# A change to a kernel

A Trainium2 kernel in raw Bass. Each change is traced through the code before it is run; then its result is given, and at the end why.

## The inputs

From the reference program:

~~~python
kernel_name = 'mk_flamingo_gated_d1_seqx_r4_0db451'
~~~

The reference program's inputs, by name, type and shape:

~~~text
x: float32 [4, 1024, 256]
ctx_1024: float32 [4, 77, 256]
itok_BxS_0_511: int32 [4, 1024]
g_xattn: float32 [1]
g_ffn: float32 [1]
L0_xattn_Wq: float32 [256, 256]
L0_xattn_Wkv: float32 [512, 256]
L0_xattn_Wo: float32 [256, 256]
L0_ffn_W_in: float32 [256, 1024]
L0_ffn_b_in: float32 [1024]
L0_ffn_W_out: float32 [1024, 256]
L0_ffn_b_out: float32 [256]
~~~

## The kernel

This version passes the check below. Parts that the changes do not touch are left out, as marked.

~~~python
from contextlib import ExitStack
import concourse.bass as bass
from concourse import mybir
P = 128
ALU = mybir.AluOpType
ACT = mybir.ActivationFunctionType
AX = mybir.AxisListType
F32 = mybir.dt.float32
F16 = mybir.dt.float16
# ... lines 10 to 16 stand in the diff
A_LEVELS = 32767.0
NEG = -3.4028234663852886e38
POW2_BITS = 0x7F800000
HALF_TOP = 16384.0
def flamingo_kernel(nc, x, ctx_kv, seg, g_xattn, g_ffn, w_q, w_kv, w_o, w_in, b_in, w_out, b_out, out):
    NB, LQ, D = x.shape
# ... lines 23 to 27 left out
    C = D // P
    FC = F // P
    TB = LQ // P
    NT = NB * TB
    NP = NT // 2
    NG = NT // 4
    GT = 4 * P
    SCALE = float(HD) ** -0.5
    with ExitStack() as ctx:
        def sem(name):
            return ctx.enter_context(nc.semaphore(name))
        base = (nc.sbuf_base + 63) // 64 * 64
        size = {F32: 4, I32: 4, F16: 2, BF16: 2, I16: 2}
        class Region:
            def __init__(self, start, length):
                self.at, self.end = start, start + length
            def put(self, name, shape, dt):
                n = size[dt]
                for d in shape[1:]:
                    n *= d
                off = (self.at + 31) // 32 * 32
                self.at = off + n
                assert self.at <= self.end, (name, self.at - self.end)
                return nc.alloc_sbuf_tensor_at(name, shape, dt, offset=off)
        HID = FC * GT * 4 * NG
# ... lines 53 to 65 stand in the diff
        win8 = keep_r.put("win8", [P, C, F], F16)
        wout8 = keep_r.put("wout8", [P, FC, D], F16)
        ident = keep_r.put("ident", [P, P], F32)
        ident16 = keep_r.put("ident16", [P, P], F16)
        neg = keep_r.put("neg", [P, NT, KW], F32)
# ... lines 71 to 76 left out
        amax_wout = keep_r.put("amax_wout", [P, FC], F32)
        sc_win = keep_r.put("sc_win", [P, FC], F32)
        sc_wout = keep_r.put("sc_wout", [P, FC], F32)
        rel_wout = keep_r.put("rel_wout", [P, FC], F32)
        top_wout = keep_r.put("top_wout", [P, 3], F32)
# ... lines 82 to 90 stand in the diff
        woT = a_r.put("woT", [P, C, D], F32)
        def pair(name, shape, dt=F32):
            return [a_r.put(f"{name}{i}", shape, dt) for i in range(2)]
        xT, q = pair("xT", [P, C, 2 * P]), pair("q", [P, 2, D])
        prod, vsel = pair("prod", [P, KW, D]), pair("vsel", [P, KW, D])
        o, oT, xn2 = pair("o", [P, 2, D]), pair("oT", [P, C, 2 * P]), pair("xn2", [P, 2, D])
# ... lines 97 to 101 left out
        mv, ve, rstd, nbias = pair("mv", [P, 2, 2]), pair("ve", [P, 2]), pair("rstd", [P, 2]), pair("nbias", [P, 2])
# ... lines 103 to 112 left out
        wout_ld = pre2_r.put("wout_ld", [P, FC, D], F32)
        w_i16 = pre2_r.put("w_i16", [P, FC, D], I16)
        win_f16 = pre2_r.put("win_f16", [P, FC, D], F16)
        seg_t = keep_r.put("seg_t", [P, NT], I32)
        seg_f = keep_r.put("seg_f", [P, NT], F32)
        jo = keep_r.put("jo", [U, KW], F32)
        kvp = keep_r.put("kvp", [U, 4, NB], F32)
# ... lines 120 to 126 stand in the diff
        y = [c_r.put(f"y{i}", [P, 4, D], F32) for i in range(2)]
        bank01 = ctx.enter_context(nc.psum_tensor("bank01", [P, 1024], F32))
        bank23 = ctx.enter_context(nc.psum_tensor("bank23", [P, 1024], F32))
        bank45 = ctx.enter_context(nc.psum_tensor("bank45", [P, 1024], F32))
        bank67 = ctx.enter_context(nc.psum_tensor("bank67", [P, 1024], F32))
        wide = [bank01, bank23, bank45, bank67]
        ps_k, ps_v = bank01, bank23
        ps_t, ps_q = bank45[:, 0:512], bank45[:, 512:1024]
        ps_o, ps_y = bank67[:, 0:512], bank67[:, 512:1024]
        s_x = [sem(f"x_loaded{b}") for b in range(NB)]
        s_ctx, s_wkv, s_segb, s_segt = sem("ctx_loaded"), sem("wkv_loaded"), [sem(f"segb_loaded{b}") for b in range(NB)], sem("segt_loaded")
        s_wq, s_wo, s_win, s_wout = sem("wq_loaded"), sem("wo_loaded"), sem("win_loaded"), sem("wout_loaded")
        s_small, s_gate = sem("bin_loaded"), sem("gates_bout_loaded")
        s_ident0, s_ident, s_jo = sem("ident_zeroed"), sem("ident_ready"), sem("jo_ready")
        s_const = sem("consts_ready")
# ... lines 142 to 144 left out
        s_wqTp, s_wqT, s_woTp, s_woT = sem("wqT_in_psum"), sem("wqT_ready"), sem("woT_in_psum"), sem("woT_ready")
# ... lines 146 to 148 left out
        s_wout8, s_rel = sem("wout8_ready"), sem("wout_row_ratio")
# ... lines 150 to 153 left out
        s_mv, s_ve, s_rstd, s_nb = sem("mean_var_ready"), sem("var_eps_ready"), sem("rstd_ready"), sem("norm_bias_ready")
        s_wqc = sem("wq_centred")
        s_xTp, s_xT = sem("xT_in_psum"), sem("xT_ready")
        s_qp, s_q = sem("q_in_psum"), sem("q_ready")
        s_kp, s_prod, s_red = sem("k_in_psum"), sem("qk_products"), sem("scores_summed")
        s_masked, s_smax, s_shift = sem("scores_masked"), sem("score_max"), sem("scores_shifted")
        s_exp, s_ssum, s_srec, s_p = sem("exp_ready"), sem("exp_sum"), sem("exp_sum_inv"), sem("probs_ready")
        s_vp, s_vc2 = sem("v_in_psum"), sem("v_copied")
        s_pv, s_pv2, s_o = sem("pv_products"), sem("pv_halves"), sem("o_tile_ready")
        s_oTp, s_oT, s_yp, s_x1 = sem("oT_in_psum"), sem("oT_ready"), sem("attn_out_in_psum"), sem("x1_ready")
# ... lines 164 to 180 stand in the diff
        out_d = out.rearrange("b (p t) d -> b p t d", p=P)
        kv_ap = [((bank23, bank67)[b // 2], b % 2 * 512) for b in range(NB)]
        ON_ACT = (3, FC - 1)
        BIN_AT = NB * U
        def by_dve(f):
            return f - sum(a < f for a in ON_ACT)
        def first(u, n):
            return not isinstance(u, int) or u >= n
        block = ctx.enter_context(nc.Block())
        @block.sync
        def _(sp):
            sp.dma_start(ctx_ld[0:LKV, :, :], ctx_kv.rearrange("b j d -> j b d")).then_inc(s_ctx, 16)
            sp.dma_start(wkv_ld[:], w_kv.rearrange("(c p) d -> p c d", p=P)).then_inc(s_wkv, 16)
            sp.dma_start(xres[:, 0:TB, :], x_d[0]).then_inc(s_x[0], 16)
            sp.dma_start(wo_ld[:], w_o.rearrange("(c p) d -> p c d", p=P)).then_inc(s_wo, 16)
            sp.dma_start(win_ld[:], w_in.rearrange("(c p) f -> p c f", p=P)).then_inc(s_win, 16)
            for b in range(1, NB):
                sp.dma_start(seg_i[:, b * LQ:(b + 1) * LQ], seg[b].partition_broadcast(U)).then_inc(s_segb[b], 16)
# ... lines 199 to 209 stand in the diff
        @block.gpsimd
# ... lines 211 to 216 stand in the diff
            for m in (ident, ident16):
                pool.affine_select(out=m[:], in_=m[:], compare_op=ALU.not_equal, fill=1.0, base=0,
                                   pattern=[[-1, P]], channel_multiplier=1).then_inc(s_ident, 1)
            pool.iota(jo[:], pattern=[[1, KW]], base=0, channel_multiplier=1,
                      allow_small_or_imprecise_dtypes=True).then_inc(s_jo, 1)
            def inv_std1(b):
                at = slice(b * TB, (b + 1) * TB)
                pool.wait_ge(s_mv1, b + 1)
                pool.tensor_tensor(ve1[:, at], mv1[:, at, 1], consts[:, 0:TB], ALU.add).then_inc(s_ve1, 1)
                pool.wait_ge(s_ve1, b + 1)
                pool.tensor_tensor(rstd1[:, at], ve1[:, at], consts[:, TB:2 * TB], ALU.pow).then_inc(s_rstd1, 1)
            def inv_std2(u, k):
                pool.wait_ge(s_mv, u + 1)
                if u >= 2:
                    pool.wait_ge(s_nb, u - 1)
                    pool.wait_ge(s_xn2, u - 1)
                pool.tensor_tensor(ve[k][:], mv[k][:, :, 1], consts[:, 0:2], ALU.add).then_inc(s_ve, 1)
                pool.wait_ge(s_ve, u + 1)
                pool.tensor_tensor(rstd[k][:], ve[k][:], consts[:, TB:TB + 2], ALU.pow).then_inc(s_rstd, 1)
            def weigh_v(u, k, t):
# ... lines 237 to 240 left out
                pool.tensor_tensor(v3, v3, pr[k][:, t].rearrange("p o h -> p (o h)").unsqueeze(2).broadcast_to([P, KW * H, HD]),
                                   ALU.mult).then_inc(s_pv, 1)
                pool.wait_ge(s_pv, n + 1)
                pool.tensor_tensor(vsel[t][:, 0:2, :], vsel[t][:, 0:2, :], vsel[t][:, 2:4, :], ALU.add).then_inc(s_pv2, 1)
# ... lines 245 to 247 left out
                pool.tensor_tensor(o[k][:, t, :], vsel[t][:, 0, :], vsel[t][:, 1, :], ALU.add).then_inc(s_o, 1)
            def step(i, k):
                if 4 <= i < NP + 4:
                    inv_std2(i - 4, k)
                if 2 <= i < NP + 2:
# ... lines 253 to 285 stand in the diff
            act.dma_start(bin_ld[:], b_in.rearrange("(c p) -> c p", p=P)).then_inc(s_small, 16)
            act.dma_start(wq_ld[:], w_q.rearrange("(c p) d -> p c d", p=P)).then_inc(s_wq, 16)
            act.dma_start(seg_i[:, 0:LQ], seg[0].partition_broadcast(U)).then_inc(s_segb[0], 16)
            act.dma_start(seg_t[:].rearrange("p (b t) -> p b t", b=NB), seg.rearrange("b (p t) -> p b t", p=P)).then_inc(s_segt, 16)
# ... lines 290 to 298 left out
            copy(ctxT[:], bank67[:].rearrange("p (c n) -> p c n", c=C)[:, :, 0:NB * U]).then_inc(s_ctxT, 1)
# ... lines 300 to 302 left out
            def kv_high(b):
                act.wait_ge(s_kvscale, b // 2 + 1)
                t, c0 = kv_ap[b]
                act.activation(kvtab[:, b, 0, :], t[0:U, c0:c0 + 2 * D], ACT.Copy, scale=kvp[:, 2, b:b + 1]).then_inc(s_kvhi, 1)
            def round_win(hf):
                act.wait_ge(s_winsc, hf + 1)
# ... lines 309 to 312 left out
                act.wait_ge(s_winq, 2 * hf + 1)
                fs = slice(hf * FC // 2, (hf + 1) * FC // 2)
                copy(win_f16[:, fs, :], w_i16[:, fs, :]).then_inc(s_winq, 1)
            def norm2(u, k):
                if first(u, 2):
# ... lines 318 to 324 stand in the diff
            def evac_oT(u, k):
                act.wait_ge(s_oTp, u + 1)
                if first(u, 2):
                    act.wait_ge(s_yp, u - 1)
                copy(oT[k][:].rearrange("p c n -> p (c n)"), ps_o).then_inc(s_oT, 1)
            def copy_v(u, t):
                n = 2 * u + t
                act.wait_ge(s_vp, n + 1)
                if first(n, 2):
                    act.wait_ge(s_o, n - 1)
                copy(vsel[t][:].rearrange("p o d -> p (o d)"), ps_v[:]).then_inc(s_vc2, 1)
            def exp(u, k):
                act.wait_ge(s_shift, u + 1)
                act.activation(e[k][:].rearrange("p t o h -> p (t o h)"), s[k][:].rearrange("p t o h -> p (t o h)"),
                               ACT.Exp, scale=SCALE).then_inc(s_exp, 1)
            def evac_xn2T(u, k):
                act.wait_ge(s_xn2Tp, u + 1)
                hold(u)
                copy(xn2T[:, u // 2, :, k * 2 * P:(k + 1) * 2 * P], ps_t.rearrange("p (c n) -> p c n", c=C)).then_inc(s_xn2T, 1)
# ... lines 344 to 348 left out
            def evac_q(u, k):
# ... lines 350 to 352 left out
                act.wait_ge(s_rstd1, u // (TB // 2) + 1)
                for t in range(2):
                    ins = act.activation(q[k][:, t, :], ps_q[:, t * D:(t + 1) * D], ACT.Copy,
                                         scale=rstd1[:, 2 * u + t:2 * u + t + 1])
                ins.then_inc(s_q, 1)
            def keep_win8(hf):
                act.wait_ge(s_w8p, hf + 1)
                copy(win8[:, :, hf * F // 2:(hf + 1) * F // 2],
# ... lines 361 to 368 stand in the diff
                if on(3):
                    evac_oT(i - 3, 1 - k)
                if on(2) and i < NP + 1:
                    copy_v(i - 2, 1)
                if on(0):
                    evac_xT(i, k)
                if on(4):
                    norm2(i - 4, k)
                if on(0):
                    evac_q(i, k)
            evac_xT(0, 0)
            act.wait_ge(s_woTp, 1)
            copy(woT[:].rearrange("p c d -> p (c d)"), ps_y).then_inc(s_woT, 1)
# ... lines 382 to 384 left out
            act.wait_ge(s_gate, 48)
            act.activation(tanhs[:], gates[:], ACT.Tanh).then_inc(s_tanh, 1)
# ... lines 387 to 398 stand in the diff
            act.activation(qx[:, 6:7], consts[:, 0:1], ACT.Gelu)
            def gelu(g, k):
                for f in range(FC):
# ... lines 402 to 404 left out
                    act.activation(hidden[:, g, f, :], bank, ACT.Gelu, bias=bin_[:, f:f + 1],
                                   scale=zscale[:, f:f + 1]).then_inc(s_h, 1)
            with act.Fori(0, NG) as g:
                gelu(g, 0)
            act.wait_ge(s_qhs, 2)
            act.wait_ge(s_rel, 1)
            def round_h(g, k):
                for m in range(FC // 2):
                    n = g * (FC // 2) + m
# ... lines 414 to 420 stand in the diff
                        act.wait_ge(s_hq, n + 1)
                        if first(g, 1):
                            if f == FC - 1:
                                act.wait_ge(s_acc, g * 4)
                            else:
                                act.wait_ge(s_hused, (g - 1) * (FC - 1) + f + 1)
                        act.activation(hhi[f][:], hq[m][:, 1, :], ACT.Copy,
                                       scale=rel_wout[:, f:f + 1]).then_inc(s_hhia, 1)
            def scale_out(g, k):
                if first(g, 2):
                    act.wait_ge(s_stored[k], 8 * g - 8 * k)
                for t in range(4):
# ... lines 433 to 438 stand in the diff
                scale_out(g - 1, 1 - g % 2)
            with act.Fori(2, NG // 2) as j:
# ... lines 441 to 447 stand in the diff
            pe.wait_ge(s_ctx, 32)
            for b in range(NB):
                for c in range(C):
                    mm = pe.transpose(bank67[:, c * 512 + b * U:c * 512 + (b + 1) * U], ctx_ld[:, b, c * P:(c + 1) * P],
                                      ident[0:U, 0:U])
# ... lines 453 to 460 left out
            def weight_T(dst, ld, landed, n, done):
# ... lines 462 to 465 left out
                mm.then_inc(done, 1)
            pe.wait_ge(s_ctxT, 2)
            pe.wait_ge(s_wkvT, 1)
            def project_kv(b):
                t, c0 = kv_ap[b]
                for c in range(C):
                    mm = pe.matmul(t[0:U, c0:c0 + 2 * D], ctxT[:, c, b * U:(b + 1) * U], wkvT[:, c, :],
                                   start=(c == 0), stop=(c == C - 1))
                mm.then_inc(s_kv, 1)
# ... lines 475 to 477 left out
            def transpose_o(u, k):
                if u < NP - 1:
                    pe.wait_ge(s_o, 2 * u + 2)
                else:
                    pe.wait_ge(s_o, 2 * u + 1)
                    pe.wait_ge(s_olast, 1)
                if first(u, 1):
                    pe.wait_ge(s_oT, u)
                for t in range(2):
                    for c in range(C):
                        mm = pe.transpose(ps_o[:, c * 2 * P + t * P:c * 2 * P + (t + 1) * P], o[k][:, t, c * P:(c + 1) * P], ident[:])
                mm.then_inc(s_oTp, 1)
# ... lines 490 to 503 left out
            def gather_v(u, t):
                n = 2 * u + t
                if first(n, 1):
                    pe.wait_ge(s_vc2, n)
                gather(ps_v, D, u, t, s_vp)
            def project(dst, src, w, done):
# ... lines 510 to 513 left out
                mm.then_inc(done, 1)
            def attn_out(u, k):
                pe.wait_ge(s_oT, u + 1)
                if first(u, 1):
                    pe.wait_ge(s_x1, u)
# ... lines 519 to 524 stand in the diff
                    pe.wait_ge(s_xT, u + 5)
                for t in range(2):
                    for c in range(C):
                        mm = pe.transpose(ps_t[:, c * 2 * P + t * P:c * 2 * P + (t + 1) * P], xn2[k][:, t, c * P:(c + 1) * P], ident[:])
                mm.then_inc(s_xn2Tp, 1)
            def transpose_x(u, k):
                pe.wait_ge(s_x[u // (TB // 2)], 16)
# ... lines 532 to 545 left out
            def step(i, k):
                on = lambda lag: lag <= i < NP + lag
                if on(2):
                    gather_v(i - 2, 0)
                if on(5):
                    transpose_xn2(i - 5, 1 - k)
                if on(3):
                    transpose_o(i - 3, 1 - k)
                if on(2):
                    gather_v(i - 2, 1)
                if on(1):
                    gather_k(i - 1, 1)
                if on(3):
                    attn_out(i - 3, 1 - k)
                if on(0):
                    transpose_x(i, k)
                    gather_k(i, 0)
                    queries(i, k)
# ... lines 564 to 569 left out
            def win_back(hf):
                pe.wait_ge(s_winq, 2 * hf + 2)
                w8p = bank67[:, hf * 512:(hf + 1) * 512].bitcast(F16).rearrange("p (c f) -> p c f", c=C)
                for f in range(FC // 2):
                    for c in range(C):
                        mm = pe.transpose(w8p[:, c, f * P:(f + 1) * P], win_f16[:, hf * (FC // 2) + f, c * P:(c + 1) * P], ident16[:])
                mm.then_inc(s_w8p, 1)
            transpose_x(0, 0)
# ... lines 578 to 611 stand in the diff
                    n = g * FC + f
                    if first(n, FC):
                        pe.wait_ge(s_h, g * FC + f - FC + 1)
                    bank = wide[f // 2 % 4][:, (f % 2) * 512:(f % 2) * 512 + GT]
# ... lines 616 to 621 stand in the diff
                    mm.then_inc(s_z, 1)
            expand(0, 0)
            expand(1, 1)
            with pe.Fori(1, NG // 2) as j:
# ... lines 626 to 631 stand in the diff
                    pe.wait_ge(s_ys, 4 * g - 4)
                for f in range(FC):
                    for r, part in enumerate((hhi, hlo)):
# ... lines 635 to 640 left out
                        for t in range(4):
# ... lines 642 to 644 left out
                            if f == FC - 1 and r == 1:
                                mm.then_inc(s_acc, 1)
# ... lines 647 to 654 left out
        def _(dve):
            chain = [0]
            def link(ins):
                chain[0] += 1
                ins.then_inc(s_vc, 1)
                dve.wait_ge(s_vc, chain[0])
# ... lines 661 to 674 left out
            def stats2(u, k):
                dve.wait_ge(s_x1, u + 1)
                for t in range(2):
                    ins = dve.bn_stats(bn2[k][:, t, :], xres[:, 2 * u + t, :])
                ins.then_inc(s_bn2, 1)
            def aggregate(u, k):
                dve.wait_ge(s_bn2, u + 1)
                if u >= 2:
                    dve.wait_ge(s_nb, u - 1)
                for t in range(2):
                    ins = dve.bn_aggr(mv[k][:, t, :], bn2[k][:, t, :])
                ins.then_inc(s_mv, 1)
            def norm_bias(u, k):
                dve.wait_ge(s_rstd, u + 1)
                if u >= 2:
                    dve.wait_ge(s_xn2, u - 1)
                for t in range(2):
                    ins = dve.tensor_scalar(nbias[k][:, t:t + 1], mv[k][:, t, 0:1], rstd[k][:, t:t + 1], -1.0, ALU.mult, ALU.mult)
                ins.then_inc(s_nb, 1)
# ... lines 694 to 711 left out
            def mask(u, k):
                s3 = s[k][:].rearrange("p t o h -> p (t o) h")
                dve.wait_ge(s_red, 2 * u + 2)
                dve.tensor_tensor(s3, s3, neg[:, bass.ds(2 * u, 2), :].rearrange("p t o -> p (t o)").unsqueeze(2)
                                  .broadcast_to([P, 2 * KW, H]), ALU.add).then_inc(s_masked, 1)
# ... lines 717 to 723 left out
            def exp_sum(u, k):
                dve.wait_ge(s_exp, u + 1)
                dve.tensor_reduce(ssum[k][:], e[k][:].rearrange("p t o h -> p t h o"), AX.X, ALU.add).then_inc(s_ssum, 1)
            def inv_sum(u, k):
                dve.wait_ge(s_ssum, u + 1)
                dve.reciprocal(srec[k][:], ssum[k][:]).then_inc(s_srec, 1)
            def probs(u, k):
                dve.wait_ge(s_srec, u + 1)
                if first(u, 2):
                    dve.wait_ge(s_pv, 2 * u - 2)
                dve.tensor_tensor(pr[k][:], e[k][:], srec[k][:].unsqueeze(2).broadcast_to([P, 2, KW, H]),
                                  ALU.mult).then_inc(s_p, 1)
            def weigh_last(u, k):
                dve.wait_ge(s_vp, 2 * NP)
                dve.wait_ge(s_p, NP)
                dve.tensor_tensor(prod[1][:].rearrange("p o (h d) -> p (o h) d", h=H), ps_v[:].rearrange("p (n d) -> p n d", d=HD),
                                  pr[k][:, 1].rearrange("p o h -> p (o h)").unsqueeze(2).broadcast_to([P, KW * H, HD]),
                                  ALU.mult).then_inc(s_lastpv, 1)
                dve.wait_ge(s_lastpv, 1)
                dve.wait_ge(s_oTp, u - 1)
                dve.tensor_reduce(o[k][:, 1, :], prod[1][:].rearrange("p o d -> p d o"), AX.X, ALU.add).then_inc(s_olast, 1)
            def residual(u, k):
                xv = xres[:, bass.ds(2 * u, 2), :].rearrange("p t d -> p (t d)")
                dve.wait_ge(s_yp, u + 1)
                hold(u)
                dve.scalar_tensor_tensor(out=xv, in0=ps_y, scalar=tanhs[:, 0:1], in1=xv, op0=ALU.mult,
                                         op1=ALU.add).then_inc(s_x1, 1)
            def largest(u, k):
                dve.wait_ge(s_xn2, u + 1)
                hold(u)
                dve.tensor_reduce(xmax[:, bass.ds(u, 1)], xn2[k][:].rearrange("p t d -> p (t d)"), AX.X, ALU.max,
                                  apply_absolute_value=True).then_inc(s_xmax, 1)
            def step(i, k):
                on = lambda lag: not isinstance(i, int) or lag <= i < NP + lag
# ... lines 758 to 773 left out
                    qk_sum(i - 1, 1 - k, 1)
                if i == NP + 1:
                    weigh_last(i - 2, k)
                if on(5):
                    largest(i - 5, 1 - k)
                if on(1):
                    mask(i - 1, 1 - k)
                if on(3):
                    residual(i - 3, 1 - k)
                if on(1):
                    score_max(i - 1, 1 - k)
                    shift(i - 1, 1 - k)
            def clamp_seg(b):
                dve.wait_ge(s_segb[b], 16)
                link(dve.tensor_scalar(seg_b[:, b * LQ:(b + 1) * LQ].rearrange("u (t p) -> u t p", t=TB),
                                       seg_i[:, b * LQ:(b + 1) * LQ].rearrange("u (p t) -> u t p", t=TB),
# ... lines 790 to 795 left out
            def kv_scales(b):
                v = slice(b, b + 2)
                dve.wait_ge(s_kv, b + 2)
                link(dve.tensor_reduce(kvp[:, 0, v], kv_ap[b][0][0:U, :].rearrange("u (b n) -> u b n", b=2), AX.X, ALU.max,
                                       apply_absolute_value=True))
# ... lines 801 to 803 left out
                dve.reciprocal(kvp[:, 2, v], kvp[:, 3, v]).then_inc(s_kvscale, 1)
                dve.wait_ge(s_kvscale, b // 2 + 1)
            def kv_low(b):
                dve.wait_ge(s_kvhi, b + 1)
                t, c0 = kv_ap[b]
                dve.scalar_tensor_tensor(out=kvtab[:, b, 1, :], in0=t[0:U, c0:c0 + 2 * D], scalar=kvp[:, 2, b:b + 1],
                                         in1=kvtab[:, b, 0, :], op0=ALU.mult, op1=ALU.subtract).then_inc(s_kvlo, 1)
            def win_scales(hf):
                v = slice(hf * FC // 2, (hf + 1) * FC // 2)
                dve.wait_ge(s_winTp, hf + 1)
                link(dve.tensor_reduce(amax_win[:, v], wide[hf][:].rearrange("p (f d) -> p f d", f=FC // 2), AX.X, ALU.max,
                                       apply_absolute_value=True))
                link(dve.tensor_scalar(amax_win[:, v], amax_win[:, v], AMAX_FLOOR, None, ALU.max))
                link(dve.reciprocal(sc_win[:, v], amax_win[:, v]))
                dve.tensor_scalar(sc_win[:, v], sc_win[:, v], W_LEVELS, None, ALU.mult).then_inc(s_winsc, 1)
            dve.wait_ge(s_wkvTp, 1)
# ... lines 820 to 829 left out
            link(dve.tensor_scalar(seg_f[:], seg_t[:], 0.0, None, ALU.max))
            for off in range(KW):
                ins = dve.tensor_scalar(neg[:, :, off], seg_f[:], float(off), NEG, ALU.is_lt, ALU.mult)
            ins.then_inc(s_neg, 1)
# ... lines 834 to 839 stand in the diff
            clamp_seg(1)
# ... lines 841 to 872 stand in the diff
                hold(g)
                dve.tensor_reduce(hmax[:, bass.ds(g * (FC // 2) + m, 1)], hidden[:, g, 2 * m:2 * m + 2, :], AX.XY, ALU.max,
# ... lines 875 to 901 stand in the diff
                for k in range(2):
# ... lines 903 to 917 stand in the diff
                if first(g, 1):
                    dve.wait_ge(s_hused, (g - 1) * (FC - 1) + f + 1)
                dve.tensor_scalar(hhi[f][:], hq[f // 2][:, f % 2, :], rel_wout[:, f:f + 1], None,
                                  ALU.mult).then_inc(s_hhi, 1)
            def low(g, f):
# ... lines 923 to 926 left out
                dve.scalar_tensor_tensor(out=hlo[f][:], in0=hq[f // 2][:, f % 2, :], scalar=rel_wout[:, f:f + 1],
                                         in1=hhi[f][:], op0=ALU.mult, op1=ALU.subtract).then_inc(s_hlo, 1)
# ... lines 929 to 933 left out
                low(g, FC - 1)
# ... lines 935 to 940 stand in the diff
    import numpy as _np
# ... lines 942 to 954 left out
~~~

## The check

Each version is built for the chip and then run in the instruction-level simulator with its race detector on. The run must end, and the outputs must be finite and agree with the reference within bounds. A version can fail by a data race, a semaphore race, a deadlock, NaN or inf, wrong values, a read of memory that it has not written, or a refusal by the build. The simulator fills memory that was never written with NaN and refuses most reads of bytes that still belong to an earlier tile.

## Change 1, to the kernel above

~~~diff
--- before.py
+++ after.py
@@ -10,7 +10,6 @@
 BF16 = mybir.dt.bfloat16
 I16 = mybir.dt.int16
 I32 = mybir.dt.int32
-RMAX = bass.bass_isa.ReduceOp.max
 LN_EPS = 1e-5
 AMAX_FLOOR = 1e-8
 W_LEVELS = 127.0
@@ -53,13 +52,14 @@
         SLOT = HID // NG
         XN2T = C * NT * P * 4
         RES = NT * D * 4
+        KEEP = 13824
         hid_r = Region(base, HID)
         a_r = Region(base, HID - XN2T)
         x2_r = Region(base + HID - XN2T, XN2T)
         pre_r = Region(base + HID - XN2T, XN2T)
-        keep_r = Region(base + HID, RES + 12800)
-        bc_r = Region(base + HID + RES + 12800, nc.sbuf_usable_end - (base + HID + RES + 12800))
-        pre2_r = Region(base + HID + RES + 12800, nc.sbuf_usable_end - (base + HID + RES + 12800))
+        keep_r = Region(base + HID, RES + KEEP)
+        bc_r = Region(base + HID + RES + KEEP, nc.sbuf_usable_end - (base + HID + RES + KEEP))
+        pre2_r = Region(base + HID + RES + KEEP, nc.sbuf_usable_end - (base + HID + RES + KEEP))
         hidden = hid_r.put("hidden", [P, NG, FC, GT], F32)
         xn2T = x2_r.put("xn2T", [P, NG, C, GT], F32)
         xres = keep_r.put("xres", [P, NT, D], F32)
@@ -82,9 +82,11 @@
         zscale = keep_r.put("zscale", [P, FC], F32)
         qx = keep_r.put("qx", [P, 8], F32)
         qh = keep_r.put("qh", [P, 8], F32)
-        hmax = keep_r.put("hmax", [P, NG * FC // 2], F32)
+        hmax = keep_r.put("hmax", [P, NG * FC // 2 + 1], F32)
         xmax = keep_r.put("xmax", [P, NP], F32)
         consts = keep_r.put("consts", [P, 16], F32)
+        ones = keep_r.put("ones", [P, P], F32)
+        diag = keep_r.put("diag", [P, P], F32)
         onehot = a_r.put("onehot", [U, KW, NT * P], BF16)
         kvtab = a_r.put("kvtab", [U, NB, 2, 2 * D], F16)
         wqT = a_r.put("wqT", [P, C, D], F32)
@@ -120,7 +122,7 @@
         xr = [bc_r.put(f"xr{i}", [P, C, GT], I16) for i in range(2)]
         xhi = [bc_r.put(f"xhi{i}", [P, C, GT], F16) for i in range(2)]
         xlo = [bc_r.put(f"xlo{i}", [P, C, GT], F16) for i in range(2)]
-        c_r = Region(base + HID + RES + 12800, nc.sbuf_usable_end - (base + HID + RES + 12800))
+        c_r = Region(base + HID + RES + KEEP, nc.sbuf_usable_end - (base + HID + RES + KEEP))
         hq = [c_r.put(f"hq{i}", [P, 2, GT], I16) for i in range(FC // 2)]
         hhi = [c_r.put(f"hhi{i}", [P, GT], F16) for i in range(FC)]
         hlo = [c_r.put(f"hlo{i}", [P, GT], F16) for i in range(FC)]
@@ -164,17 +166,18 @@
         s_xn2, s_xn2Tp, s_xn2T = sem("xn2_ready"), sem("xn2T_in_psum"), sem("xn2T_ready")
         s_xmax = sem("xn2_max")
         s_pace = [sem("pace_vector"), sem("pace_scalar")]
-        s_xall, s_qxr, s_qxs = sem("x_amax_row"), sem("x_amax_all"), sem("x_scale_ready")
+        s_xall, s_qxr, s_qxs = sem("x_amax_diagonal"), sem("x_amax_in_psum"), sem("x_scale_ready")
         s_bias = sem("bout_scaled")
         s_xr, s_xhi, s_xq = sem("x_rounded"), sem("x_hi_ready"), sem("x_quantised")
         s_z, s_h, s_hm = sem("z_in_psum"), sem("hidden_ready"), sem("hidden_pair_max")
-        s_hall, s_qhr, s_qhs = sem("h_amax_row"), sem("h_amax_all"), sem("h_scale_ready")
-        s_lib, s_lastpv, s_olast = sem("reduce_library_loaded"), sem("last_pv_products"), sem("last_o_tile_ready")
-        s_wrow, s_wall = sem("wout_amax_row"), sem("wout_amax_all")
+        s_hall, s_qhr, s_qhs = sem("h_amax_diagonal"), sem("h_amax_in_psum"), sem("h_scale_ready")
+        s_lastpv, s_olast = sem("last_pv_products"), sem("last_o_tile_ready")
+        s_wrow, s_wall = sem("wout_amax_diagonal"), sem("wout_amax_in_psum")
         s_x1b = sem("x1_with_bias")
+        s_hq0, s_xn2b = sem("first_hidden_half_rounded"), sem("last_xn2_tile_ready")
         s_hq, s_hhi, s_hlo = sem("hidden_rounded"), sem("hidden_hi_ready"), sem("hidden_lo_ready")
         s_hused, s_acc, s_ys = sem("hidden_chunk_used"), sem("out_in_psum"), sem("out_scaled")
-        s_base = sem("residual_stored")
+        s_base, s_out = sem("residual_stored"), sem("last_group_ready")
         s_stored = [sem("stored_even"), sem("stored_odd")]
         s_last = [sem("last_half0_stored"), sem("last_half1_stored")]
         x_d = x.rearrange("b (p t) d -> b p t d", p=P)
@@ -199,11 +202,13 @@
             for b in range(1, NB):
                 sp.dma_start(xres[:, TB * b:TB * (b + 1), :], x_d[b]).then_inc(s_x[b], 16)
             sp.dma_start(wout_ld[:], w_out.rearrange("(c p) d -> p c d", p=P)).then_inc(s_wout, 16)
-            for g in range(NG):
+            for g in range(NG - 1):
                 b, t0 = g * 4 // TB, g * 4 % TB
                 sp.wait_ge(s_x1b, g + 1)
                 sp.dma_start(out_d[b, :, t0:t0 + 4, :], xres[:, 4 * g:4 * g + 4, :]).then_inc(s_base, 16)
-            sp.wait_ge(s_base, 16 * NG)
+            sp.wait_ge(s_out, 1)
+            sp.dma_start(out_d[NB - 1, :, TB - 4:TB - 2, :], y[(NG - 1) % 2][:, 0:2, :]).then_inc(s_last[0], 16)
+            sp.wait_ge(s_base, 16 * (NG - 1))
             for k in range(2):
                 sp.wait_ge(s_stored[k], 16 * ((NG - k) // 2))
                 sp.wait_ge(s_last[k], 16)
@@ -211,6 +216,7 @@
         def _(pool):
             pool.memset(ident[:], 0.0).then_inc(s_ident0, 1)
             pool.memset(ident16[:], 0.0).then_inc(s_ident0, 1)
+            pool.memset(ones[:], 1.0).then_inc(s_const, 1)
             pool.memset(consts[:, 0:TB], LN_EPS).then_inc(s_const, 1)
             pool.memset(consts[:, TB:2 * TB], -0.5).then_inc(s_const, 1)
             pool.wait_ge(s_ident0, 2)
@@ -253,33 +259,22 @@
                     weigh_v(i - 2, k, 0)
                     if i < NP + 1:
                         weigh_v(i - 2, k, 1)
-            pool.wait_ge(s_const, 2)
-            pool.partition_all_reduce(qx[:, 7:8], consts[:, 0:1], P, RMAX).then_inc(s_lib, 1)
+            pool.wait_ge(s_const, 3)
             inv_std1(0)
             for i in range(NP + 4):
                 if 4 <= i <= NB + 2:
                     inv_std1(i - 3)
                 step(i, i % 2)
-            pool.wait_ge(s_xall, 1)
-            pool.partition_all_reduce(qx[:, 1:2], qx[:, 0:1], P, RMAX).then_inc(s_qxr, 1)
-            pool.wait_ge(s_wrow, 1)
-            pool.partition_all_reduce(top_wout[:, 1:2], top_wout[:, 0:1], P, RMAX).then_inc(s_wall, 1)
             pool.wait_ge(s_bias, 1)
             for g in range(NG):
                 v = xres[:, 4 * g:4 * g + 4, :]
-                pool.wait_ge(s_xq, min(g + 2, NG))
+                pool.wait_ge(s_xq, min(g + 3, NG + 1))
                 pool.tensor_tensor(v, v, bout[:].unsqueeze(1).broadcast_to([P, 4, D]), ALU.add).then_inc(s_x1b, 1)
-            pool.wait_ge(s_hall, 1)
-            pool.partition_all_reduce(qh[:, 1:2], qh[:, 0:1], P, RMAX).then_inc(s_qhr, 1)
-            pool.wait_ge(s_base, 16 * NG)
+            pool.wait_ge(s_base, 16 * (NG - 1))
             for g in range(NG - 1):
                 b, t0 = g * 4 // TB, g * 4 % TB
                 pool.wait_ge(s_ys, 4 * g + 4)
                 pool.dma_start(out_d[b, :, t0:t0 + 4, :], y[g % 2][:], accum_op=ALU.add).then_inc(s_stored[g % 2], 16)
-            for hf in range(2):
-                pool.wait_ge(s_ys, 4 * NG - 2 + 2 * hf)
-                pool.dma_start(out_d[NB - 1, :, TB - 4 + 2 * hf:TB - 2 + 2 * hf, :],
-                               y[(NG - 1) % 2][:, 2 * hf:2 * hf + 2, :], accum_op=ALU.add).then_inc(s_last[hf], 16)
         @block.scalar
         def _(act):
             act.dma_start(ctx_ld[LKV:U, :, :], ctx_kv[:, LKV - 1, :].partition_broadcast(U - LKV)).then_inc(s_ctx, 16)
@@ -318,7 +313,7 @@
                     act.wait_ge(s_xn2Tp, u - 1)
                     act.wait_ge(s_xmax, u - 1)
                 act.wait_ge(s_nb, u + 1)
-                for t in range(2):
+                for t in range(2 if u < NP - 1 else 1):
                     ins = act.activation(xn2[k][:, t, :], xres[:, 2 * u + t, :], ACT.Identity,
                                          bias=nbias[k][:, t:t + 1], scale=rstd[k][:, t:t + 1])
                 ins.then_inc(s_xn2, 1)
@@ -361,8 +356,11 @@
                      bank67[:, hf * 512:(hf + 1) * 512].bitcast(F16).rearrange("p (c f) -> p c f", c=C)).then_inc(s_w8, 1)
             def step(i, k):
                 on = lambda lag: lag <= i < NP + lag
+                if i == NP + 1:
+                    copy_v(i - 2, 0)
                 if on(2):
                     exp(i - 2, k)
+                if on(2) and i < NP + 1:
                     copy_v(i - 2, 0)
                 if on(5):
                     evac_xn2T(i - 5, 1 - k)
@@ -387,12 +385,16 @@
             step(1, 1)
             kv_high(2)
             kv_high(3)
-            for i in range(2, NP + 3):
+            for i in range(2, NP + 2):
                 step(i, i % 2)
+            evac_oT(NP - 1, 1)
+            evac_xn2T(NP - 3, 1)
+            norm2(NP - 2, 0)
             round_win(0)
-            step(NP + 3, 1)
+            norm2(NP - 1, 1)
+            evac_xn2T(NP - 2, 0)
             keep_win8(0)
-            step(NP + 4, 0)
+            evac_xn2T(NP - 1, 1)
             round_win(1)
             keep_win8(1)
             act.wait_ge(s_qxs, 1)
@@ -414,7 +416,8 @@
                     if first(n, FC // 2):
                         act.wait_ge(s_hlo, 2 * n + 2 - FC)
                         hold(g)
-                    act.activation(hq[m][:], hidden[:, g, 2 * m:2 * m + 2, :], ACT.Copy,
+                    c0 = 1 if isinstance(g, int) and n == 0 else 0
+                    act.activation(hq[m][:, c0:2, :], hidden[:, g, 2 * m + c0:2 * m + 2, :], ACT.Copy,
                                    scale=qh[:, 3:4]).then_inc(s_hq, 1)
                     f = 2 * m + 1
                     if f in ON_ACT:
@@ -433,6 +436,7 @@
                     act.wait_ge(s_acc, g * 4 + t + 1)
                     bank = wide[2 * k + t // 2][:, (t % 2) * 512:(t % 2) * 512 + D]
                     act.activation(y[k][:, t, :], bank, ACT.Copy, scale=qh[:, 5:6]).then_inc(s_ys, 1)
+            act.activation(hq[0][:, 0, :], hidden[:, 0, 0, :], ACT.Copy, scale=qh[:, 3:4]).then_inc(s_hq0, 1)
             round_h(0, 0)
             for g in range(1, 4):
                 round_h(g, g % 2)
@@ -441,7 +445,8 @@
                 for k in range(2):
                     round_h(2 * j + k, k)
                     scale_out(2 * j + k - 1, 1 - k)
-            scale_out(NG - 1, 1)
+            act.wait_ge(s_out, 2)
+            act.dma_start(out_d[NB - 1, :, TB - 2:TB, :], y[(NG - 1) % 2][:, 2:4, :]).then_inc(s_last[1], 16)
         @block.tensor
         def _(pe):
             pe.wait_ge(s_ident, 2)
@@ -519,6 +524,8 @@
                 project(ps_y, oT[k], woT, s_yp)
             def transpose_xn2(u, k):
                 pe.wait_ge(s_xn2, u + 1)
+                if u == NP - 1:
+                    pe.wait_ge(s_xn2b, 1)
                 if isinstance(u, int) and u + 5 > NP:
                     pe.wait_ge(s_xn2T, u)
                 else:
@@ -578,34 +585,50 @@
             weight_T(ps_y, wo_ld, s_wo, 16, s_woTp)
             pe.wait_ge(s_wqT, 1)
             queries(0, 0)
+            pe.wait_ge(s_woT, 1)
+            project_kv(2)
             pe.wait_ge(s_oh, 1)
             pe.wait_ge(s_kvlo, 2)
             gather_k(0, 0)
+            project_kv(3)
             step(1, 1)
-            pe.wait_ge(s_woT, 1)
-            project_kv(2)
-            project_kv(3)
+            def spread(psum, ready, done):
+                pe.wait_ge(ready, 1)
+                pe.matmul(psum, ones[:], diag[:], start=True, stop=True).then_inc(done, 1)
+            pe.wait_ge(s_const, 3)
+            spread(ps_v[:, 0:P], s_wrow, s_wall)
+            pe.wait_ge(s_rel, 1)
             step(2, 0)
             pe.wait_ge(s_kvlo, NB)
-            for i in range(3, NP + 2):
+            for i in range(3, NP + 1):
                 if 4 <= i <= NB + 1:
                     pe.wait_ge(s_oh, i - 2)
                 step(i, i % 2)
+            gather_v(NP - 1, 0)
+            transpose_xn2(NP - 4, 0)
+            gather_v(NP - 1, 1)
             pe.wait_ge(s_win, 16)
             pe.wait_ge(s_prod, 2 * NP)
             win_T(0)
+            transpose_o(NP - 2, 0)
+            attn_out(NP - 2, 0)
+            transpose_o(NP - 1, 1)
+            attn_out(NP - 1, 1)
+            transpose_xn2(NP - 3, 1)
             pe.wait_ge(s_lastpv, 1)
             win_T(1)
-            step(NP + 2, 0)
-            step(NP + 3, 1)
+            transpose_xn2(NP - 2, 0)
             pe.wait_ge(s_oT, NP)
             win_back(0)
-            step(NP + 4, 0)
+            transpose_xn2(NP - 1, 1)
             pe.wait_ge(s_x1, NP)
+            pe.wait_ge(s_q, NP)
+            spread(ps_q[:, 0:P], s_xall, s_qxr)
             win_back(1)
             pe.wait_ge(s_xn2T, NP)
             def expand(g, k):
-                pe.wait_ge(s_xq, g + 1)
+                if first(g, 1):
+                    pe.wait_ge(s_xq, g + 2)
                 for f in range(FC):
                     if isinstance(g, int) and g == 0 and f % (FC // 2) == 0:
                         pe.wait_ge(s_w8, 2 * f // FC + 1)
@@ -616,6 +639,8 @@
                     at = 0
                     for c in range(C):
                         for part in (xhi, xlo):
+                            if isinstance(g, int) and g == 0 and f == 0:
+                                pe.wait_ge(s_xhi if part is xhi else s_xq, c + 1)
                             mm = pe.matmul(bank, win8[:, c, f * P:(f + 1) * P], part[k][:, c, :],
                                            start=(at == 0), stop=(at == 2 * C - 1))
                             at += 1
@@ -626,6 +651,7 @@
                 for k in range(2):
                     expand(2 * j + k, k)
             pe.wait_ge(s_h, NG * FC)
+            spread(bank01[:, 0:P], s_hall, s_qhr)
             pe.wait_ge(s_wout8, 1)
             def contract(g, k):
                 if first(g, 2):
@@ -834,6 +860,20 @@
             dve.wait_ge(s_neg, 1)
             step(1, 1)
             kv_scales(2)
+            def top_of(psum, ready, out):
+                dve.wait_ge(ready, 1)
+                link(dve.tensor_reduce(out, psum, AX.X, ALU.max))
+            dve.wait_ge(s_wout, 16)
+            dve.wait_ge(s_ident, 2)
+            link(dve.tensor_reduce(amax_wout[:], wout_ld[:], AX.X, ALU.max, apply_absolute_value=True))
+            link(dve.tensor_scalar(amax_wout[:], amax_wout[:], AMAX_FLOOR, None, ALU.max))
+            link(dve.tensor_reduce(top_wout[:, 0:1], amax_wout[:], AX.X, ALU.max))
+            dve.tensor_scalar(diag[:], ident[:], top_wout[:, 0:1], None, ALU.mult).then_inc(s_wrow, 1)
+            link(dve.reciprocal(sc_wout[:], amax_wout[:]))
+            link(dve.tensor_scalar(sc_wout[:], sc_wout[:], W_LEVELS, None, ALU.mult))
+            top_of(ps_v[:, 0:P], s_wall, top_wout[:, 1:2])
+            link(dve.reciprocal(top_wout[:, 2:3], top_wout[:, 1:2]))
+            dve.tensor_scalar(rel_wout[:], amax_wout[:], top_wout[:, 2:3], None, ALU.mult).then_inc(s_rel, 1)
             step(2, 0)
             kv_low(2)
             kv_low(3)
@@ -841,32 +881,60 @@
             make_onehot(1)
             dve.wait_ge(s_tanh, 1)
             step(3, 1)
-            for i in range(4, NP + 2):
+            for i in range(4, NP + 1):
                 if i <= NB + 2:
                     stats1(i - 3)
                 step(i, i % 2)
                 if i <= NB + 1:
                     clamp_seg(i - 2)
                     make_onehot(i - 2)
+            stats2(NP - 3, 1)
+            exp_sum(NP - 1, 1)
+            aggregate(NP - 3, 1)
+            inv_sum(NP - 1, 1)
+            probs(NP - 1, 1)
+            norm_bias(NP - 3, 1)
+            weigh_last(NP - 1, 1)
+            largest(NP - 4, 0)
+            residual(NP - 2, 0)
+            stats2(NP - 2, 0)
+            aggregate(NP - 2, 0)
             win_scales(0)
-            step(NP + 2, 0)
-            step(NP + 3, 1)
-            win_scales(1)
-            step(NP + 4, 0)
+            norm_bias(NP - 2, 0)
+            residual(NP - 1, 1)
+            stats2(NP - 1, 1)
+            aggregate(NP - 1, 1)
+            largest(NP - 3, 1)
+            norm_bias(NP - 1, 1)
+            dve.wait_ge(s_nb, NP)
+            dve.wait_ge(s_xn2Tp, NP - 2)
+            dve.tensor_scalar(xn2[1][:, 1, :], xres[:, 2 * NP - 1, :], rstd[1][:, 1:2], nbias[1][:, 1:2], ALU.mult,
+                              ALU.add).then_inc(s_xn2b, 1)
+            largest(NP - 2, 0)
+            dve.wait_ge(s_xn2b, 1)
+            largest(NP - 1, 1)
             dve.wait_ge(s_xmax, NP)
-            dve.tensor_reduce(qx[:, 0:1], xmax[:], AX.X, ALU.max).then_inc(s_xall, 1)
+            link(dve.tensor_reduce(qx[:, 0:1], xmax[:], AX.X, ALU.max))
+            dve.tensor_scalar(diag[:], ident[:], qx[:, 0:1], None, ALU.mult).then_inc(s_xall, 1)
             dve.tensor_scalar(bout[:], bout[:], tanhs[:, 1:2], None, ALU.mult).then_inc(s_bias, 1)
-            dve.wait_ge(s_qxr, 1)
+            top_of(ps_q[:, 0:P], s_qxr, qx[:, 1:2])
             link(dve.tensor_scalar(qx[:, 2:3], qx[:, 1:2], AMAX_FLOOR, 1.0 / A_LEVELS, ALU.max, ALU.mult))
             link(dve.reciprocal(qx[:, 3:4], qx[:, 2:3]))
+            def quantise_first():
+                for c in range(C):
+                    dve.tensor_scalar(xr[0][:, c, :], xn2T[:, 0, c, :], qx[:, 3:4], None, ALU.mult).then_inc(s_xr, 1)
+                    dve.wait_ge(s_xr, c + 1)
+                    dve.tensor_copy(xhi[0][:, c, :], xr[0][:, c, :]).then_inc(s_xhi, 1)
+                    dve.wait_ge(s_xhi, c + 1)
+                    dve.tensor_tensor(xlo[0][:, c, :], xr[0][:, c, :], xhi[0][:, c, :], ALU.subtract).then_inc(s_xq, 1)
             def quantise_x(g, k):
                 if first(g, 2):
                     dve.wait_ge(s_z, (g - 1) * FC)
                     hold(g)
                 dve.tensor_scalar(xr[k][:], xn2T[:, g, :, :], qx[:, 3:4], None, ALU.mult).then_inc(s_xr, 1)
-                dve.wait_ge(s_xr, g + 1)
+                dve.wait_ge(s_xr, g + 2)
                 dve.tensor_copy(xhi[k][:], xr[k][:]).then_inc(s_xhi, 1)
-                dve.wait_ge(s_xhi, g + 1)
+                dve.wait_ge(s_xhi, g + 2)
                 dve.tensor_tensor(xlo[k][:], xr[k][:], xhi[k][:], ALU.subtract).then_inc(s_xq, 1)
             def hidden_max(g, m):
                 dve.wait_ge(s_h, g * FC + 2 * m + 2)
@@ -875,27 +943,19 @@
                                   apply_absolute_value=True).then_inc(s_hm, 1)
             def stage_b(g, k, last=False):
                 for m in range(FC // 2):
-                    hidden_max(g, m)
+                    if not (isinstance(g, int) and g == NG - 1 and m == FC // 2 - 1):
+                        hidden_max(g, m)
                 if not last:
                     quantise_x(g + 2, k)
-            quantise_x(0, 0)
+            quantise_first()
             link(dve.tensor_scalar(qx[:, 4:5], qx[:, 2:3], 1.0 / W_LEVELS, None, ALU.mult))
             dve.tensor_scalar(zscale[:], amax_win[:], qx[:, 4:5], None, ALU.mult).then_inc(s_qxs, 1)
             quantise_x(1, 1)
-            dve.wait_ge(s_wout, 16)
-            link(dve.tensor_reduce(amax_wout[:], wout_ld[:], AX.X, ALU.max, apply_absolute_value=True))
-            link(dve.tensor_scalar(amax_wout[:], amax_wout[:], AMAX_FLOOR, None, ALU.max))
-            dve.tensor_reduce(top_wout[:, 0:1], amax_wout[:], AX.X, ALU.max).then_inc(s_wrow, 1)
-            link(dve.reciprocal(sc_wout[:], amax_wout[:]))
-            link(dve.tensor_scalar(sc_wout[:], sc_wout[:], W_LEVELS, None, ALU.mult))
             stage_b(0, 0)
             for f in range(FC):
                 ins = dve.tensor_scalar(w_i16[:, f, :], wout_ld[:, f, :], sc_wout[:, f:f + 1], None, ALU.mult)
             link(ins)
             dve.tensor_copy(wout8[:], w_i16[:]).then_inc(s_wout8, 1)
-            dve.wait_ge(s_wall, 1)
-            link(dve.reciprocal(top_wout[:, 2:3], top_wout[:, 1:2]))
-            dve.tensor_scalar(rel_wout[:], amax_wout[:], top_wout[:, 2:3], None, ALU.mult).then_inc(s_rel, 1)
             link(dve.tensor_scalar(qh[:, 4:5], top_wout[:, 1:2], tanhs[:, 1:2], 1.0 / W_LEVELS, ALU.mult, ALU.mult))
             stage_b(1, 1)
             with dve.Fori(1, NG // 2 - 1) as j:
@@ -903,15 +963,22 @@
                     stage_b(2 * j + k, k)
             stage_b(NG - 2, 0, last=True)
             stage_b(NG - 1, 1, last=True)
-            dve.wait_ge(s_hm, NG * FC // 2)
-            dve.tensor_reduce(qh[:, 0:1], hmax[:], AX.X, ALU.max).then_inc(s_hall, 1)
-            dve.wait_ge(s_qhr, 1)
+            for hf in range(2):
+                dve.wait_ge(s_h, NG * FC - 1 + hf)
+                dve.tensor_reduce(hmax[:, NG * FC // 2 - 1 + hf:NG * FC // 2 + hf], hidden[:, NG - 1, FC - 2 + hf, :], AX.X, ALU.max,
+                                  apply_absolute_value=True).then_inc(s_hm, 1)
+            dve.wait_ge(s_hm, NG * FC // 2 + 1)
+            link(dve.tensor_reduce(qh[:, 0:1], hmax[:], AX.X, ALU.max))
+            dve.tensor_scalar(diag[:], ident[:], qh[:, 0:1], None, ALU.mult).then_inc(s_hall, 1)
+            top_of(bank01[:, 0:P], s_qhr, qh[:, 1:2])
             link(dve.tensor_scalar(qh[:, 2:3], qh[:, 1:2], AMAX_FLOOR, 1.0 / A_LEVELS, ALU.max, ALU.mult))
             dve.reciprocal(qh[:, 3:4], qh[:, 2:3]).then_inc(s_qhs, 1)
             dve.tensor_scalar(qh[:, 5:6], qh[:, 2:3], qh[:, 4:5], None, ALU.mult).then_inc(s_qhs, 1)
             dve.wait_ge(s_rel, 1)
             def high(g, f):
-                if f % 2 == 0:
+                if isinstance(g, int) and g == 0 and f == 0:
+                    dve.wait_ge(s_hq0, 1)
+                elif f % 2 == 0 or isinstance(g, int) and g == 0 and f == 1:
                     dve.wait_ge(s_hq, g * (FC // 2) + f // 2 + 1)
                 if f in ON_ACT:
                     return
@@ -935,6 +1002,14 @@
             split_h(0)
             with dve.Fori(1, NG) as g:
                 split_h(g)
+            dve.wait_ge(s_stored[(NG - 1) % 2], 16 * (NG // 2 - 1))
+            for hf in range(2):
+                dve.wait_ge(s_acc, 4 * (NG - 1) + 2 * hf + 2)
+                k = (NG - 1) % 2
+                acc = wide[2 * k + hf][:].rearrange("p (t n) -> p t n", t=2)[:, :, 0:D]
+                dve.scalar_tensor_tensor(out=y[k][:, 2 * hf:2 * hf + 2, :], in0=acc, scalar=qh[:, 5:6],
+                                         in1=xres[:, 4 * (NG - 1) + 2 * hf:4 * (NG - 1) + 2 * hf + 2, :], op0=ALU.mult,
+                                         op1=ALU.add).then_inc(s_out, 1)
 _INS = ["x", "ctx_1024", "itok_BxS_0_511", "g_xattn", "g_ffn", "L0_xattn_Wq", "L0_xattn_Wkv", "L0_xattn_Wo",
         "L0_ffn_W_in", "L0_ffn_b_in", "L0_ffn_W_out", "L0_ffn_b_out"]
 def kernel(**inputs):
~~~

### Trace

1. Diff, in order.
- `RMAX` goes.
- `KEEP = 13824` replaces 12800 and moves the starts of `bc_r`, `pre2_r` and `c_r`.
- `hmax` gains a column; `ones` and `diag` are added, 512 bytes each per partition.
- Semaphores: `s_lib` goes; `s_hq0`, `s_xn2b` and `s_out` arrive.
- SP stores the residual for NG-1 groups, plus half of the last group.
- Pool: memset of `ones`, the `s_const` wait becomes 3, all-reduces go, `s_xq` thresholds shift, last accumulating stores go.
- ACT: half of the last `norm2`, a reordered tail, a split first `hq`, no `scale_out(NG - 1, 1)`, a last store.
- PE: `project_kv(2)` and `project_kv(3)` move earlier, `spread` is added on banks of `ps_v`, `ps_q` and `bank01`, the tail is unrolled, and `expand` waits change.
- DVE: the w_out scales move early, the tail is unrolled, and `quantise_first`, the split last maximum and the final add arrive.

2. Sizes. `bank67[:, hf*512...]` bitcast to F16 holds 1024 = C*F/2 values; `ps_o` holds C*2*P = 512, so C=2, D=256, F=1024, FC=8. `kv_ap` pairs four tables over bank23 and bank67, so NB=4. NG is symbolic in the printed code; `hmax`, `Fori(2, NG // 2)` and the SBUF size suit NG=8, NT=32, NP=16. `ones` and `diag` take exactly the 1024 added bytes, and `hmax` goes from 128 to 132, which costs at most 32 more after alignment. Lines 71 to 76 are left out, so the `keep_r` total cannot be formed. With 131072+32768+13824+32768 = 210432 bytes, `c_r` ends 2560 below 208 KiB less `base`; `base` is not given.

3. Does the early `spread(ps_v[:, 0:P], s_wrow, s_wall)` collide in bank23? Tables 0 and 1 lived there; `pe.wait_ge(s_kvlo, 2)` precedes it, and `kv_low` follows `kv_high` through `s_kvhi`. The next writer is `gather_v(0,0)` in `step(2, 0)`, behind `pe.wait_ge(s_rel, 1)`, which DVE raises after its linked read of the bank. `ones` is covered by `pe.wait_ge(s_const, 3)`. `diag` is written before `s_wrow`. Its later rewrites come after DVE waits on `s_wall` and `s_qxr`, so PE has finished reading. Closed.

4. Can the early block block itself? DVE waits for `s_wall` after its `step(1, 1)` and `kv_scales(2)`. PE reaches `spread` after `project_kv(2)`, `project_kv(3)` and its own `step(1, 1)`. The only new wait ahead of them is `s_woT`, raised by ACT after `evac_xT(0, 0)`, whose transpose PE issued earlier. `project_kv(3)` writes `bank67[:, 512:]`, where woT sat, only after `s_woT`. Closed.

5. PE tail. Old step 17 (NP+1) held `gather_v(15, 0)`, `transpose_xn2(12, 0)`, `transpose_o(14, 0)`, `gather_v(15, 1)`, `attn_out(14, 0)`. Steps 18 to 20 held transposes of xn2 13, 14, 15 and the o/attention pair of 15. The new list has every one, plus `win_T(0)`, `win_T(1)`, `win_back(0)`, `win_back(1)`. `attn_out(15, 1)` waits for `s_x1` 15, given by DVE `residual(14, 0)`, which stands before `win_scales(0)`. `win_T(0)` goes into bank01 after `s_prod` 32. `win_T(1)` goes into bank23 after `s_lastpv`. These close.

6. ACT tail. `evac_oT(15)`, `evac_xn2T(13)`, `norm2(14)`, `round_win(0)`, `norm2(15)`, `evac_xn2T(14)`, `keep_win8(0)`, `evac_xn2T(15)`, `round_win(1)`, `keep_win8(1)`. `round_win(hf)` begins with `act.wait_ge(s_winsc, hf + 1)`: it needs 1, then 2.

7. DVE tail. `s_winsc` is incremented once per `win_scales(hf)`, by the last `tensor_scalar(...).then_inc(s_winsc, 1)`. The old order was `win_scales(0)`, `step(NP + 2, 0)`, `step(NP + 3, 1)`, `win_scales(1)`, `step(NP + 4, 0)`. The new order around it is `aggregate(14, 0)`, `win_scales(0)`, `norm_bias(14, 0)`, `residual(15, 1)`, `stats2(15, 1)`, `aggregate(15, 1)`, `largest(13, 1)`, `norm_bias(15, 1)`, the `xn2[1]` write, `largest(14, 0)`, `largest(15, 1)`, then the reduction of `xmax`. Is `win_scales(1)` placed elsewhere? The hunk removes it with a minus line and no plus line brings it back. The hunk header promises 60 new lines, and counting from `make_onehot(1)` to the `s_h` wait in `hidden_max` gives 60, so none is lost in print. The other DVE hunks add no call either. The left-out DVE lines are unchanged, and in the passing code the two calls matched the two thresholds.

8. Consequence. `s_winsc` stops at 1. ACT reaches `round_win(1)` and waits for 2 for ever. PE `win_back(1)` needs `s_winq` 4; only `round_win(0)` ran, so `s_winq` stays at 2. PE never reaches `expand(0, 0)`. DVE passes `quantise_first` and `quantise_x(1, 1)`, then stops in `stage_b(0, 0)` at `dve.wait_ge(s_h, 2)`, since ACT never runs Gelu. No engine can free another.

9. Does something fail before that? The new DVE write of `xn2[1][:, 1, :]` waits for `s_xn2Tp` 14, when `transpose_xn2(13)` has read the buffer, and the earlier DVE reader `largest(13, 1)` is covered by `dve.wait_ge(s_nb, NP)`, since `norm_bias(15, 1)`, which raises that count to 16, comes after it on the strict FIFO queue the Trainium skill gives VectorE. ACT writes only tile 0 of that last pair, so the two writes are disjoint. PE waits for both through `s_xn2b`. `weigh_last(15, 1)` waits for `s_oTp` 14, past the last reader of `o[1]`. `spread(ps_q[:, 0:P], ...)` comes after `s_q` 16, and `ps_t` is the other bank of bank45. `win_back(0)` overwrites `ps_o` after `s_oT` 16. None races.

10. Places after the stall. In `expand(0, 0)` at f=0 the per-chunk waits `s_xhi` and `s_xq` at c+1 match `quantise_first`'s two increments; later `quantise_x` thresholds `g + 2` match. The final add reads `xres` that Pool finished under `s_x1b`, though DVE has no direct wait on it; its order would run through `s_stored`. This lies beyond the stall and cannot be met first.

11. Weighing. The missing `win_scales(1)` starves `s_winsc` on every schedule, and the work before it traces clean. The unformed space sum is the only rival, and it would be a build refusal. The forecast is a hang: ACT, PE and DVE stop together.

Verdict before the run: it deadlocks (chance of passing: 3 in 100).

### Result

The version read memory that it had not written, or went out of bounds.

~~~text
RuntimeError: Attempt to read data for sbuf tensor amax_win_62 (id: 19) accessed memory that's partially uninitialized
~~~

## Trying a fix

Step 7 found it: `win_scales(1)` is called nowhere. `amax_win` thus keeps columns 4 to 7 unwritten, and DVE reads all eight for `zscale`, short of the `stage_b` wait in step 8. The call must return after `norm_bias(NP - 1, 1)`, when PE can reach `win_T(1)`.

~~~diff
--- before.py
+++ after.py
@@ -912,4 +912,5 @@
                               ALU.add).then_inc(s_xn2b, 1)
             largest(NP - 2, 0)
+            win_scales(1)
             dve.wait_ge(s_xn2b, 1)
             largest(NP - 1, 1)
~~~

The call fills the upper half of `amax_win` and `sc_win` and lifts `s_winsc` to 2 for `round_win(1)`. PE needs only `residual(NP - 2, 0)` and earlier DVE work to reach `win_T(1)`, so the printed waits form no cycle. The main risk was hidden: the final add reads the last group of `xres` with no direct wait on `s_x1b`, relying on `s_stored`. The left-out body of `win_T` is a smaller one. Chance of passing: 83 in 100.

The patched version failed with a data race.

~~~text
RaceCondition: Single-core race (core 0)
READ(xres_51) without proper synchronization with prior op WRITE(xres_51) which is Pool instruction #154, but this READ is only synchronized with Pool instructions through #153.
Prior Instruction I-585 :  PL TensorTensor wait:S[x_quantised]>=9 out=[dt.float32@xres_51_set+7168:[[8192, 128], [1, 1024]]] in=[dt.float32@xres_51_set+7168:[[8192, 128], [1, 1024]], dt.float32@bout_57_set:[[256, 128], [0, 4], [1, 256]]] op=AluOpType.add  update:S[x1_with_bias]++1
[cut]
~~~

### A second try, on top of the first

The run shows the first fault gone: `win_scales(1)` now fills `amax_win`, and another fault it hid appears. The message, cut after the prior instruction, names that Pool add as #154: it writes `xres` from element 7168 = 28 * 256, so it is group 7, NG - 1. The READ, synchronised only through #153, is likely the new final add. DVE waits there for `s_stored` and `s_acc`, not `s_x1b`. The stores behind `s_stored` follow Pool's wait on `s_base`, which SP feeds in full only after `s_x1b` reaches 7; program order on Pool does not prove the eighth add complete. The change removed the eighth residual store, whose wait covered it. DVE must wait for `s_x1b` at NG before the add; one wait before the loop covers both halves.

~~~diff
--- before.py
+++ after.py
@@ -1004,4 +1004,5 @@
             with dve.Fori(1, NG) as g:
                 split_h(g)
+            dve.wait_ge(s_x1b, NG)
             dve.wait_ge(s_stored[(NG - 1) % 2], 16 * (NG // 2 - 1))
             for hf in range(2):
~~~

Each Pool add raises `s_x1b` once, so a count of 8 includes the add on group 7. That add needs `s_xq` at 9, which `quantise_first` (2) and seven `quantise_x` calls supply long before this wait, so no deadlock follows. Both halves read `xres` after it. The half stores are ordered by `s_out`, and `y[1]` by `s_stored` at 48. A further fault past the add, in the last stores or the output values, is the remaining risk. Chance of passing: 90 in 100.

The patched version passed the check.

The run confirms both edits together: `win_scales(1)` supplies the missing write, and the wait on `s_x1b` was the only difference from the raced version. Both faults are cured, and no part of the change is given up; the patched version was not run on a chip. The first try's "must return after `norm_bias(NP - 1, 1)`" is too strict: the printed waits let the call stand earlier, for example after `residual(NP - 1, 1)`.

## Why change 1 failed

The deciding rule is the checker's: a DVE instruction may not read memory never written. The missing writer comes from the code. DVE's way to the `zscale` line is open, since `spread(ps_q[:, 0:P], s_xall, s_qxr)` precedes `win_back(1)` on PE and `norm2(NP - 1, 1)` and `evac_xn2T(NP - 2, 0)` precede `round_win(1)` on ACT. The passing kernel had `win_scales(1)` before its last step.

For the second fault the rule is that a read on another engine needs a wait that is ordered after the write's completion, such as one on the writer's own count or on one raised behind such a wait; here the later issue of Pool's DMAs is not such an order. Before the change the last group was added to `out` by an accumulating store, and DVE did not read `xres` there.

A chip would be harmed by the first fault (not run): `zscale` would take leftover bytes, and ACT would wait for ever at `act.wait_ge(s_winsc, hf + 1)` with hf = 1, since only one increment exists.

The trace in hindsight. Step 8 followed the semaphore `s_winsc` and not the buffers that `win_scales` writes. It says DVE "passes `quantise_first` and `quantise_x(1, 1)`", skipping the printed `zscale` line between them. Listing the readers of `amax_win` and `sc_win` would have put the unwritten read ahead of the hang. Step 11 then named space as "the only rival"; its claim that the work before the stall "traces clean", and with it the forecast of a hang, is false for the same reason.

Step 10 is also too lenient: "its order would run through `s_stored`". The second run showed that it does not: nothing there waited for `s_x1b` to reach NG, and Pool issue order is not completion order. The patched version adds that wait. Step 10 was right that this lies beyond the stall, but should have counted it as a second fault.

Step 9 is loose in "PE waits for both through `s_xn2b`": that semaphore counts only DVE's tile, and ACT's tile is covered by `pe.wait_ge(s_xn2, u + 1)`. This did not bear on either failure.

To carry over. When a reordering drops a call, list the buffers it wrote as well as the semaphores it raised, and place each remaining reader against the first starved wait on that reader's engine: an unwritten read may come before the hang. When it moves a last read to another engine, find the wait, direct or through another engine, that follows the last write's completion.
